# Edge-gated graph convolution with batch norms, followed by a normalised graph convolution

A Trainium2 kernel in raw Bass, and a series of changes to it. Each change is traced through the code, then its result is given.

The kernel runs as a sequence of blocks in which each engine has its own program and named semaphores order them. The first block normalises the node rows, builds tables in DRAM and finds whether the destinations of each group of 1024 edges fit one window of 64 nodes; `when_fits` later picks the short path or the general path over all windows. The edge block gathers source rows, transposes them on PE, adds edge and destination products in the PSUM tiles `ps_tot`, copies them to `tot` on ScalarE and takes batch statistics on VectorE. After a block that turns the statistics into scale and shift, another works on pairs of groups through `pipelined`, where each part of an engine's step has a lag, and sums messages per node with one-hot matmuls. The remaining blocks normalise the nodes, repeat the gather and window sums for the second layer and write the output.

## The inputs

The reference program's inputs, by name, type and shape:

~~~text
x: float32 [3125, 64]
src: int32 [103125]
dst: int32 [103125]
edge_attr_64: float32 [103125, 64]
edge_weight: float32 [103125]
L0_gnn_W_full: float32 [192, 128]
L0_gnn_b_full: float32 [128]
L0_gnn_bn1_g: float32 [128]
L0_gnn_bn1_b: float32 [128]
L0_gnn_bn2_g: float32 [64]
L0_gnn_bn2_b: float32 [64]
L1_gnn_W: float32 [64, 64]
L1_gnn_b: float32 [64]
~~~

## The kernel

This version passes the check below. Parts that the changes do not touch are left out, as marked.

~~~python
import numpy as np
import concourse.bass as bass
from concourse import mybir
from contextlib import ExitStack
P = 128
SLOTS = 8
GROUP = P * SLOTS
HALF = GROUP // 2
WIN = 64
WINB = 128
EPS = 1e-5
CAP = 40.0
def build_gnn(nc, x, src, dst, edge_attr, w_full, b_full, bn1_g, bn1_b, bn2_g, bn2_b, w1, b1, out):
    fp32, i32 = mybir.dt.float32, mybir.dt.int32
    ALU, ACT, AX = mybir.AluOpType, mybir.ActivationFunctionType, mybir.AxisListType
    N, F = x.shape
    E = src.shape[0]
    D = 2 * F
    NG = -(-E // GROUP)
    NFULL = E // GROUP
    TAIL = E - NFULL * GROUP
    PAIRS = NFULL // 2
    assert NFULL % 2 == 0 and 0 < TAIL and NG == NFULL + 1 and NG <= P
    NT = 25
    NP = N // NT
    assert NP * NT == N and NP <= P
    NW, NWB = -(-N // WIN), -(-N // WINB)
    TP, TR = TAIL // SLOTS, TAIL % SLOTS
# ... lines 29 to 40 left out
    h_tab = nc.dram_tensor("h_tab", (N, F), fp32).ap()
    b_tab = nc.dram_tensor("b_tab", (N + WINB, D), fp32).ap()
    total_d = nc.dram_tensor("total_d", (D, NG * GROUP), fp32).ap()
    affine_d = nc.dram_tensor("affine_d", (D, 3), fp32).ap()
    g_tab = nc.dram_tensor("g_tab", (N, F), fp32).ap()
    ctx = ExitStack()
    with ctx:
        def sb(name, shape, dt=fp32, scope=None):
            return (scope or ctx).enter_context(nc.sbuf_tensor(name, shape, dt))
        def psum(name, shape, scope):
            return scope.enter_context(nc.psum_tensor(name, shape, fp32))
        def sem(name):
            return ctx.enter_context(nc.semaphore(name))
        X = sb("X", [NP, NT, F])
        H = sb("H", [NP, NT, F])
# ... lines 56 to 65 left out
        agg2 = sb("agg2", [F, N + WIN])
        stats = sb("stats", [D, n_stats, 6])
        passed = sem("passed")
        def settle(eng):
            eng.sem_inc(passed, 1)
        def when_fits(eng, emit):
            fits = eng.value_load(fits_i[0:1, 0:1], min_val=0, max_val=1)
            with eng.If(fits == 1):
                emit(False)
            with eng.Else():
                emit(True)
        with ExitStack() as st:
            d_rows = sb("d_rows", [NG, GROUP], i32, st)
# ... lines 79 to 81 left out
            HT = sb("HT", [F + 1, NT, NP], fp32, st)
# ... lines 83 to 91 left out
            x_in, d_in, w_in = sem("x_in"), sem("d_in"), sem("w_in")
            consts, dve, act_ln, act_ht = sem("consts"), sem("dve"), sem("act_ln"), sem("act_ht")
            h_ready, ht_ps, b_ps, b_sb = sem("h_ready"), sem("ht_ps"), sem("b_ps"), sem("b_sb")
            spread_ready, spread_ps, tabs_out = sem("spread_ready"), sem("spread_ps"), sem("tabs_out")
            zero_ready, ones_ready = sem("zero_ready"), sem("ones_ready")
            chunks = [(c, min(4, NT - 4 * c)) for c in range(-(-NT // 4))]
            with nc.Block() as block:
                @block.sync
                def _(sp):
                    sp.dma_start(X[:, :, :], x.rearrange("(p t) f -> p t f", t=NT)).then_inc(x_in, 16)
                    sp.dma_start(d_rows[0:NFULL, :], dst[0:NFULL * GROUP].rearrange("(g e) -> g e", e=GROUP)).then_inc(d_in, 16)
                    sp.dma_start(d_rows[NFULL:NG, 0:TAIL], dst[NFULL * GROUP:E].rearrange("(g e) -> g e", g=1)).then_inc(d_in, 16)
                    fill = min(TAIL, GROUP - TAIL)
                    assert TAIL + fill == GROUP
                    sp.dma_start(d_rows[NFULL:NG, TAIL:GROUP], dst[E - fill:E].rearrange("(g e) -> g e", g=1)).then_inc(d_in, 16)
                    sp.dma_start(w_dst[0:F, :], w_full[F:2 * F, :]).then_inc(w_in, 16)
                    sp.dma_start(w_dst[F:F + 1, :], b_full.rearrange("(a f) -> a f", a=1)).then_inc(w_in, 16)
                    sp.dma_start(w_edge[0:F, :], w_full[0:F, :]).then_inc(w_in, 16)
                    sp.dma_start(w_edge[F:D, :], w_full[2 * F:3 * F, :]).then_inc(w_in, 16)
                    sp.wait_ge(zero_ready, 1)
                    sp.dma_start(b_tab[N:N + WINB, :], zero_rows[:, :]).then_inc(tabs_out, 16)
                    sp.wait_ge(h_ready, 1)
                    sp.dma_start(h_tab.rearrange("(p t) f -> p t f", t=NT), H[:, :, :]).then_inc(tabs_out, 16)
                    sp.wait_ge(b_sb, len(chunks))
                    sp.dma_start(b_tab[0:N, :].rearrange("(p t) f -> p t f", t=NT), Brows[:, :, :]).then_inc(tabs_out, 16)
                    sp.wait_ge(tabs_out, 48)
                @block.gpsimd
                def _(pool):
                    nc.gpsimd.memset(zero_rows[:, :], 0.0).then_inc(zero_ready, 1)
                    nc.gpsimd.memset(ident[:, :], 0.0).then_inc(consts, 1)
                    nc.gpsimd.iota(part[:, :], pattern=[[0, 1]], base=0, channel_multiplier=1,
                                   allow_small_or_imprecise_dtypes=True).then_inc(consts, 1)
                    nc.gpsimd.iota(iota_w[:, :], pattern=[[1, WIN]], base=0, channel_multiplier=0,
                                   allow_small_or_imprecise_dtypes=True).then_inc(consts, 1)
                    nc.gpsimd.iota(win_p[:, :], pattern=[[WINB, NWB]], base=0, channel_multiplier=1,
                                   allow_small_or_imprecise_dtypes=True).then_inc(consts, 1)
                    nc.gpsimd.iota(win_c[:, :], pattern=[[WIN, NW]], base=0, channel_multiplier=0,
                                   allow_small_or_imprecise_dtypes=True).then_inc(consts, 1)
                    nc.gpsimd.memset(agg2[:, :], 0.0).then_inc(consts, 1)
                    nc.gpsimd.memset(agg[:, :], 0.0).then_inc(consts, 1)
                    pool.wait_ge(consts, 7)
                    nc.gpsimd.affine_select(out=ident[:, :], in_=ident[:, :], compare_op=ALU.not_equal, fill=1.0,
                                            base=0, pattern=[[-1, P]], channel_multiplier=1).then_inc(consts, 1)
                @block.vector
                def _(v):
                    done = [0]
                    def step(ins):
                        done[0] += 1
                        ins.then_inc(dve, 1)
                        v.wait_ge(dve, done[0])
                    def per_node(k):
                        return row[:, k, :].unsqueeze(2).to_broadcast([NP, NT, F])
                    nc.vector.memset(HT[F:F + 1, :, :], 1.0).then_inc(ones_ready, 1)
                    v.wait_ge(x_in, 16)
                    step(nc.vector.reduce_sum(row[:, 0, :], X[:, :, :], axis=AX.X))
# ... lines 147 to 149 left out
                    step(nc.vector.reduce_sum(row[:, 0, :], sq[:, :, :], axis=AX.X))
                    step(nc.vector.tensor_scalar(row[:, 2, :], row[:, 0, :], 1.0 / F, EPS, ALU.mult, ALU.add))
                    v.wait_ge(act_ln, 1)
                    step(nc.vector.reciprocal(row[:, 3, :], row[:, 1, :]))
                    step(nc.vector.tensor_tensor(sq[:, :, :], H[:, :, :], per_node(3), ALU.mult))
                    nc.vector.tensor_scalar(H[:, :, :], sq[:, :, :], 0.0, None, ALU.max).then_inc(h_ready, 1)
                    v.wait_ge(d_in, 48)
                    step(nc.vector.tensor_reduce(lo_hi[:, 0:1], d_rows[:, :], axis=AX.X, op=ALU.min))
                    step(nc.vector.tensor_reduce(lo_hi[:, 1:2], d_rows[:, :], axis=AX.X, op=ALU.max))
                    step(nc.vector.tensor_tensor(lo_hi[:, 2:3], lo_hi[:, 1:2], lo_hi[:, 0:1], ALU.subtract))
                    nc.vector.tensor_copy(spread[:, 0, :], lo_hi[:, 0:1].to_broadcast([NG, P])).then_inc(spread_ready, 1)
                    nc.vector.tensor_copy(spread[:, 1, :], lo_hi[:, 2:3].to_broadcast([NG, P])).then_inc(spread_ready, 1)
                    v.wait_ge(spread_ps, 2)
                    v.wait_ge(consts, 8)
                    step(nc.vector.tensor_copy(base_bc[:, :], ps_g[:, 0, :]))
                    step(nc.vector.tensor_scalar(base_p[:, :], base_bc[:, :], part[:, 0:1], None, ALU.add))
                    step(nc.vector.tensor_copy(base_i[:, :], base_bc[0:1, :]))
                    step(nc.vector.reduce_max(flag[:, 0:1], ps_g[:, 1, :], axis=AX.X))
                    step(nc.vector.tensor_scalar(flag[:, 1:2], flag[:, 0:1], float(WIN) - 0.5, None, ALU.is_lt))
                    step(nc.vector.tensor_copy(fits_i[:, :], flag[0:1, 1:2]))
                @block.scalar
                def _(a):
                    a.wait_ge(dve, 6)
                    nc.scalar.activation(row[:, 1, :], row[:, 2, :], ACT.Sqrt).then_inc(act_ln, 1)
                    for c, k in chunks:
                        a.wait_ge(ht_ps, c + 1)
                        nc.scalar.activation(HT[0:F, 4 * c:4 * c + k, :], ps_t[c % 2][:, 0:k, :], ACT.Copy).then_inc(act_ht, 1)
                        a.wait_ge(b_ps, c + 1)
                        nc.scalar.activation(Brows[:, 4 * c:4 * c + k, :], ps_b[c % 2][:, 0:k, :], ACT.Copy).then_inc(b_sb, 1)
                @block.tensor
                def _(pe):
                    pe.wait_ge(consts, 8)
                    pe.wait_ge(ones_ready, 1)
                    pe.wait_ge(w_in, 64)
                    pe.wait_ge(h_ready, 1)
                    for c, k in chunks:
                        if c >= 2:
                            pe.wait_ge(act_ht, c - 1)
                        for t in range(k):
                            last = nc.tensor.transpose(ps_t[c % 2][:, t, :], H[:, 4 * c + t, :], ident[0:NP, 0:NP])
                        last.then_inc(ht_ps, 1)
                        pe.wait_ge(act_ht, c + 1)
                        if c >= 2:
                            pe.wait_ge(b_sb, c - 1)
                        for t in range(k):
                            last = nc.tensor.matmul(ps_b[c % 2][:, t, :], HT[:, 4 * c + t, :], w_dst[:, :],
                                                    start=True, stop=True)
                        last.then_inc(b_ps, 1)
                    pe.wait_ge(spread_ready, 2)
                    for k in range(2):
                        nc.tensor.matmul(ps_g[:, k, :], spread[:, k, :], ident[0:NG, 0:NG],
                                         start=True, stop=True).then_inc(spread_ps, 1)
        with ExitStack() as st:
            idx = sb("idx", [P, 2, SLOTS], i32, st)
            Z = sb("Z", [P, 2, SLOTS, D], fp32, st)
            ZT = sb("ZT", [D, 2, HALF], fp32, st)
            d_row = sb("d_row", [P, 2, GROUP], i32, st)
            hot_t = sb("hot_t", [WINB, 2, GROUP], fp32, st)
            B_win = sb("B_win", [WINB, 2, D], fp32, st)
            tot = sb("tot", [D, 2, GROUP], fp32, st)
            ps_z = [psum(f"ps_z{h}", [D, HALF], st) for h in range(2)]
            ps_tot = [[psum(f"ps_tot{u}{h}", [D, HALF], st) for h in range(2)] for u in range(2)]
            idx_in = [sem(f"idx_in{u}") for u in range(2)]
            edge_in = [sem(f"edge_in{u}") for u in range(2)]
# ... lines 214 to 217 left out
            zt_ps, zt_sb, zt_used = sem("zt_ps"), sem("zt_sb"), sem("zt_used")
            hot_ready, win_used, tail_set = sem("hot_ready"), sem("win_used"), sem("tail_set")
            tot_ps, tot_sb, tot_bn = sem("tot_ps"), sem("tot_sb"), sem("tot_bn")
            LEAD = 4
            def groups(eng, group):
                with eng.Fori(0, PAIRS) as i:
                    for u in range(2):
                        group(i, u, 2 * i + u, False)
                group(PAIRS, 0, NFULL, True)
            with nc.Block() as block:
                @block.sync
                def _(sp):
                    def stage(general):
                        def group(i, u, g, tail):
# ... lines 232 to 240 left out
                            else:
                                sp.dma_start(idx[:, u, :], src[ds(e0, GROUP)].rearrange("(p s) -> p s", s=SLOTS)).then_inc(idx_in[u], 16)
                                sp.dma_start(Z[:, u, :, F:D], edge_attr[ds(e0, GROUP), :].rearrange("(p s) f -> p s f", s=SLOTS)).then_inc(edge_in[u], 16)
                            sp.wait_ge(tot_ps, 2 * g + 2)
                            sp.dma_start(d_row[:, u, 0:d_cols], dst[ds(e0, d_cols)].unsqueeze(0).to_broadcast([P, d_cols])).then_inc(drow_in[u], 16)
                            if general:
                                with sp.Fori(0, NWB) as r:
                                    sp.wait_ge(win_used, g * NWB + r + 1)
                                    sp.dma_start(B_win[:, 0, :], b_tab[ds(r * WINB, WINB), :]).then_inc(bwin_in[0], 16)
                            else:
# ... lines 251 to 253 left out
                    when_fits(sp, stage)
                @block.gpsimd
                def _(pool):
                    def group(i, u, g, tail):
                        pool.wait_ge(idx_in[u], 16 * i + (32 if tail else 16))
                        settle(pool)
                        for s in range(SLOTS):
                            pool.indirect_dma_start(Z[:, u, s, 0:F], None, h_tab[:, :],
                                                    bass.IndirectOffsetOnAxis(ap=idx[:, u, s:s + 1], axis=0)).then_inc(gathered[u], 16)
                    groups(pool, group)
                @block.vector
                def _(v):
                    v.sem_inc(tot_bn, LEAD)
                    def stage(general):
                        def hot(scalar, u, place):
                            return nc.vector.tensor_scalar(hot_t[:, place, :], d_row[:, u, :], scalar, None, ALU.is_equal)
                        def group(i, u, g, tail):
# ... lines 271 to 274 left out
                                nc.vector.memset(d_row[:, u, TAIL:GROUP], -1).then_inc(tail_set, 1)
                                v.wait_ge(tail_set, 3)
                            v.wait_ge(drow_in[u], 16 * i + 16)
                            if general:
                                settle(v)
                                with v.Fori(0, NWB) as r:
                                    v.wait_ge(win_used, g * NWB + r + 1)
                                    hot(win_p[:, ds(r, 1)], u, 0).then_inc(hot_ready, 1)
                            else:
                                v.wait_ge(tot_ps, 2 * g + 2)
                                hot(base_p[:, ds(g, 1)], u, u).then_inc(hot_ready, 1)
                            for h in range(2):
                                v.wait_ge(tot_sb, 2 * g + h + 1 + LEAD)
                                half = tot[:, u, h * HALF:(h + 1) * HALF]
                                if tail:
                                    half = half.rearrange("f (s p) -> f s p", p=P)
                                    for first, last, valid, at in tail_parts[h]:
                                        done = nc.vector.bn_stats(stats[:, at, :], half[:, first:last + 1, 0:valid])
                                    done.then_inc(tot_bn, 1)
                                else:
                                    nc.vector.bn_stats(stats[:, 2 * g + h, :], half).then_inc(tot_bn, 1)
                        groups(v, group)
                    when_fits(v, stage)
                @block.scalar
                def _(a):
                    a.sem_inc(tot_sb, LEAD)
                    for u in range(2):
                        a.sem_inc(tot_out[u], 16)
                    def group(i, u, g, tail):
                        for h in range(2):
                            a.wait_ge(zt_ps, 2 * g + h + 1)
                            a.wait_ge(zt_used, 2 * g + h - 1 + LEAD)
                            nc.scalar.activation(ZT[:, h, :], ps_z[h][:, :], ACT.Copy).then_inc(zt_sb, 1)
                        a.wait_ge(tot_out[u], 16 * i + 16)
                        a.wait_ge(tot_bn, 2 * g + 2)
                        for h in range(2):
                            a.wait_ge(tot_ps, 2 * g + h + 1 + LEAD)
                            nc.scalar.activation(tot[:, u, h * HALF:(h + 1) * HALF], ps_tot[u][h][:, :], ACT.Copy).then_inc(tot_sb, 1)
                        a.wait_ge(tot_sb, 2 * g + 2 + LEAD)
                        a.dma_start(total_d[:, ds(g * GROUP, GROUP)], tot[:, u, :]).then_inc(tot_out[u], 16)
                    groups(a, group)
                    a.wait_ge(tot_out[0], 16 * (PAIRS + 2))
                    a.wait_ge(tot_out[1], 16 * (PAIRS + 1))
                @block.tensor
                def _(pe):
                    pe.sem_inc(zt_used, LEAD)
                    pe.sem_inc(tot_ps, LEAD)
                    pe.sem_inc(win_used, 1)
                    def stage(general):
                        def rows_at_dst(u, place, h, stop):
                            edges = hot_t[:, place, :].rearrange("w (p s) -> w s p", s=SLOTS)[:, 4 * h:4 * h + 4, :]
                            return nc.tensor.matmul(ps_tot[u][h][:, :], B_win[:, place, :], edges, start=False, stop=stop)
                        def group(i, u, g, tail):
                            pe.wait_ge(gathered[u], 16 * SLOTS * i + 16 * SLOTS)
                            pe.wait_ge(edge_in[u], 16 * i + (32 if tail else 16))
                            for h in range(2):
                                for s in range(4):
                                    last = nc.tensor.transpose(ps_z[h][:, s * P:(s + 1) * P], Z[:, u, 4 * h + s, :], ident[:, :])
                                last.then_inc(zt_ps, 1)
                            for h in range(2):
                                pe.wait_ge(zt_sb, 2 * g + h + 1)
                                pe.wait_ge(tot_sb, 2 * g + h + 1)
                                nc.tensor.matmul(ps_tot[u][h][:, :], w_edge[:, :], ZT[:, h, :], start=True, stop=False).then_inc(zt_used, 1)
                            if general:
                                settle(pe)
                                with pe.Fori(0, NWB) as r:
                                    pe.wait_ge(hot_ready, g * NWB + r + 1)
                                    pe.wait_ge(bwin_in[0], 16 * (g * NWB + r) + 16)
                                    rows_at_dst(u, 0, 0, False)
                                    rows_at_dst(u, 0, 1, False).then_inc(win_used, 1)
                                pe.wait_ge(win_used, g * NWB + NWB + 1)
                                pe.sem_inc(tot_ps, 2)
                            else:
                                pe.wait_ge(hot_ready, g + 1)
                                pe.wait_ge(bwin_in[u], 16 * i + 16)
                                for h in range(2):
                                    rows_at_dst(u, u, h, True).then_inc(tot_ps, 1)
                        groups(pe, group)
                    when_fits(pe, stage)
        filt, core = sb("filt", [P, 3]), sb("core", [P, 3])
        with ExitStack() as st:
            mv = sb("mv", [D, 2], fp32, st)
            gb = sb("gb", [D, 2], fp32, st)
            tmp = sb("tmp", [D, 4], fp32, st)
            aff = sb("aff", [D, 3], fp32, st)
            gb_in, bn, rt, aff_out, aff_in = sem("gb_in"), sem("bn"), sem("rt"), sem("aff_out"), sem("aff_in")
            with nc.Block() as block:
                @block.sync
                def _(sp):
                    sp.dma_start(gb[:, 0:1], bn1_g.rearrange("(f a) -> f a", a=1)).then_inc(gb_in, 16)
                    sp.dma_start(gb[:, 1:2], bn1_b.rearrange("(f a) -> f a", a=1)).then_inc(gb_in, 16)
                    sp.wait_ge(bn, 8)
                    sp.dma_start(affine_d[:, :], aff[:, :]).then_inc(aff_out, 16)
                    sp.wait_ge(aff_out, 16)
                    for k in range(2):
                        sp.dma_start(filt[k * F:(k + 1) * F, :], affine_d[0:F, :]).then_inc(aff_in, 16)
                        sp.dma_start(core[k * F:(k + 1) * F, :], affine_d[F:D, :]).then_inc(aff_in, 16)
                    sp.wait_ge(aff_in, 64)
                @block.vector
                def _(v):
                    def step(n, ins):
                        ins.then_inc(bn, 1)
                        v.wait_ge(bn, n)
                    step(1, nc.vector.bn_aggr(mv[:, :], stats[:, :, :].rearrange("f k s -> f (k s)")))
                    step(2, nc.vector.tensor_scalar(tmp[:, 0:1], mv[:, 1:2], EPS, None, ALU.add))
                    v.wait_ge(rt, 1)
                    step(3, nc.vector.reciprocal(tmp[:, 2:3], tmp[:, 1:2]))
                    v.wait_ge(gb_in, 32)
                    step(4, nc.vector.tensor_tensor(aff[:, 0:1], tmp[:, 2:3], gb[:, 0:1], ALU.mult))
                    step(5, nc.vector.tensor_tensor(tmp[:, 3:4], mv[:, 0:1], aff[:, 0:1], ALU.mult))
                    step(6, nc.vector.tensor_tensor(aff[:, 1:2], gb[:, 1:2], tmp[:, 3:4], ALU.subtract))
                    step(7, nc.vector.tensor_scalar(aff[0:F, 0:2], aff[0:F, 0:2], -1.0, None, ALU.mult))
                    step(8, nc.vector.tensor_scalar(aff[:, 2:3], aff[:, 1:2], -1.0, CAP, ALU.mult, ALU.add))
                @block.scalar
                def _(a):
                    a.wait_ge(bn, 2)
                    nc.scalar.activation(tmp[:, 1:2], tmp[:, 0:1], ACT.Sqrt).then_inc(rt, 1)
        class WindowSums:
# ... lines 393 to 405 left out
            def start_tensor(self, pe):
                pe.sem_inc(self.summed, 2)
            def load_dst(self, sp, u, g, tail):
                e0 = g * GROUP
                sp.wait_ge(self.d_used, g + 1)
                if tail:
                    sp.wait_ge(self.d_set, 1)
                    sp.dma_start(self.d_e[0:TP, u, :], dst[e0:e0 + TP * SLOTS].rearrange("(p s) -> p s", s=SLOTS)).then_inc(self.d_in[u], 16)
                    sp.dma_start(self.d_e[TP:TP + 1, u, 0:TR], dst[e0 + TP * SLOTS:E].rearrange("(p s) -> p s", p=1)).then_inc(self.d_in[u], 16)
                else:
                    sp.dma_start(self.d_e[:, u, :], dst[ds(e0, GROUP)].rearrange("(p s) -> p s", s=SLOTS)).then_inc(self.d_in[u], 16)
# ... lines 417 to 433 left out
            def adds_fit(self, v, u, g):
                first = v.value_load(base_i[0:1, ds(g, 1)], min_val=0, max_val=N - 1)
                v.wait_ge(self.summed, g + 3)
                v.wait_ge(self.added, g + 2)
                window = self.into[:, ds(first, WIN)]
                nc.vector.tensor_tensor(window, window, self.ps[u][:, :], ALU.add).then_inc(self.added, 1)
            def all_windows(self, v, i, u, g, tail):
                self.dst_arrived(v, i, u, g, tail)
                settle(v)
                with v.Fori(0, NW) as r:
                    k = g * NW + r
                    v.wait_ge(self.added, k + 2)
                    self.one_hot(v, u, 0, win_c[:, ds(r, 1)], k).then_inc(self.hot_ready, 1)
                    v.wait_ge(self.summed, k + 3)
                    window = self.into[:, ds(r * WIN, WIN)]
                    nc.vector.tensor_tensor(window, window, self.ps[0][:, :], ALU.add).then_inc(self.added, 1)
                v.sem_inc(self.d_used, 1)
            def products(self, pe, general, lhs, g, u):
                def tiles(place):
                    for s in range(SLOTS):
                        last = nc.tensor.matmul(self.ps[place][:, :], lhs(s), self.hot[:, place, s, :],
                                                start=(s == 0), stop=(s == SLOTS - 1))
                    return last
                if general:
                    settle(pe)
                    with pe.Fori(0, NW) as r:
                        pe.wait_ge(self.hot_ready, g * NW + r + 1)
                        pe.wait_ge(self.added, g * NW + r + 2)
                        tiles(0).then_inc(self.summed, 1)
                else:
                    pe.wait_ge(self.hot_ready, g + 1)
                    pe.wait_ge(self.added, g + 1)
                    tiles(u).then_inc(self.summed, 1)
        with ExitStack() as st:
            W2 = [P, 2, 2, HALF]
            Ft, Ct = sb("Ft", W2, fp32, st), sb("Ct", W2, fp32, st)
            low_f, low_c = sb("low_f", W2, fp32, st), sb("low_c", W2, fp32, st)
# ... lines 471 to 480 left out
            msg_ps, msg_sb, ones_set = sem("msg_ps"), sem("msg_sb"), sem("ones_set")
            def pipelined(eng, parts):
                def step(parity, half, k_of):
                    for fn, lag in parts:
                        b = (parity - lag) % 2
                        fn(half + (parity - lag - b) // 2, b, k_of - lag, 2)
                for k in range(2):
                    for fn, lag in parts:
                        if k >= lag:
                            fn((k - lag) // 2, (k - lag) % 2, k - lag, 2)
                with eng.Fori(1, PAIRS // 2) as j:
                    for parity in range(2):
                        step(parity, j, 2 * j + parity)
                for k in range(PAIRS, PAIRS + 3):
                    for fn, lag in parts:
                        if k - lag <= PAIRS:
                            fn((k - lag) // 2, (k - lag) % 2, k - lag, 2 if k - lag < PAIRS else 1)
            assert PAIRS % 2 == 0 and PAIRS >= 4
            with nc.Block() as block:
                @block.sync
                def _(sp):
                    def load(n, b, k, nu):
                        sp.wait_ge(y_r, k + 1)
                        for tile, f0 in ((Ft, 0), (Ct, F)):
                            for h in range(2):
                                from_ = total_d[f0:f0 + F, ds(k * (2 * GROUP), nu * GROUP)].rearrange("f (u h e) -> f h u e", u=nu, h=2)
                                sp.dma_start(tile[h * F:(h + 1) * F, b, 0:nu, :], from_[:, h, :, :]).then_inc(total_in[b], 16)
                    def load_dst(n, b, k, nu):
                        for u in range(nu):
                            sums.load_dst(sp, u, 2 * k + u, nu == 1)
                    pipelined(sp, [(load, 0), (load_dst, 1)])
                @block.vector
                def _(v):
                    v.sem_inc(y_r, 2)
                    v.sem_inc(soft_r, 2)
                    sums.start_vector(v)
                    def stage(general):
                        def affine(n, b, k, nu):
                            v.wait_ge(total_in[b], 64 * n + 64)
                            v.wait_ge(exp_c, k + 1)
                            v.wait_ge(soft_r, k + 1)
                            nc.vector.tensor_scalar(low_f[:, b, 0:nu, :], Ft[:, b, 0:nu, :], filt[:, 0:1], filt[:, 2:3],
                                                    ALU.mult, ALU.min).then_inc(low_f_r, 1)
                            nc.vector.tensor_scalar(low_c[:, b, 0:nu, :], Ct[:, b, 0:nu, :], core[:, 0:1], core[:, 2:3],
                                                    ALU.mult, ALU.min).then_inc(low_c_r, 1)
                            nc.vector.tensor_scalar(y[:, b, 0:nu, :], Ct[:, b, 0:nu, :], core[:, 0:1], core[:, 1:2],
                                                    ALU.mult, ALU.add).then_inc(y_r, 1)
                        def hots(n, b, k, nu):
                            if not general:
                                for u in range(nu):
                                    sums.hots_fit(v, k, u, 2 * k + u, nu == 1)
                        def softplus(n, b, k, nu):
                            v.wait_ge(ln_c, k + 1)
                            v.wait_ge(y_r, k + 3)
                            nc.vector.tensor_tensor(soft[:, b, 0:nu, :], y[:, b, 0:nu, :], soft[:, b, 0:nu, :],
                                                    ALU.max).then_inc(soft_r, 1)
                        def add(n, b, k, nu):
                            for u in range(nu):
                                if general:
                                    sums.all_windows(v, k, u, 2 * k + u, nu == 1)
                                else:
                                    sums.adds_fit(v, u, 2 * k + u)
                        pipelined(v, [(add, 2), (affine, 0), (softplus, 1), (hots, 1)])
                    when_fits(v, stage)
                @block.scalar
                def _(a):
                    a.sem_inc(exp_c, 2)
                    a.sem_inc(msg_sb, 2)
                    def functions(n, b, k, nu):
                        at = (slice(None), b, slice(0, nu), slice(None))
                        a.wait_ge(low_f_r, k + 1)
                        a.wait_ge(msg_t_r, k + 1)
                        nc.scalar.activation(sig[at], low_f[at], ACT.Exp, bias=filt[:, 1:2]).then_inc(exp_f, 1)
                        a.wait_ge(low_c_r, k + 1)
                        nc.scalar.activation(soft[at], low_c[at], ACT.Exp, bias=core[:, 1:2]).then_inc(exp_c, 1)
# ... lines 556 to 560 left out
                        nc.scalar.activation(sig[at], sig[at], ACT.Exp, scale=-1.0).then_inc(sig_r, 1)
                    def by_edge(n, b, k, nu):
                        for u in range(nu):
                            a.wait_ge(msg_ps, 2 * k + u + 5)
                            nc.scalar.activation(msg[:, u, :, 0:F].rearrange("p (h c) f -> p c h f", h=2),
                                                 ps_m[u][:, :, :].rearrange("p c (h f) -> p c h f", h=2), ACT.Copy).then_inc(msg_sb, 1)
                    pipelined(a, [(functions, 0), (by_edge, 1)])
                @block.gpsimd
                def _(pool):
                    pool.sem_inc(msg_t_r, 2)
                    nc.gpsimd.memset(msg[:, :, :, F:F + 1], 1.0).then_inc(ones_set, 1)
                    def multiply(n, b, k, nu):
                        at = (slice(None), b, slice(0, nu), slice(None))
                        pool.wait_ge(sig_r, k + 1)
                        pool.wait_ge(soft_r, k + 3)
                        pool.wait_ge(msg_ps, 2 * k + 2)
                        nc.gpsimd.tensor_tensor(msg_t[at], sig[at], soft[at], ALU.mult).then_inc(msg_t_r, 1)
                    pipelined(pool, [(multiply, 0)])
                @block.tensor
                def _(pe):
                    pe.sem_inc(msg_ps, 4)
                    sums.start_tensor(pe)
                    def stage(general):
                        pe.wait_ge(ones_set, 1)
                        def pair(n, b, k, nu):
                            pe.wait_ge(msg_t_r, k + 3)
                            for u in range(nu):
                                pe.wait_ge(msg_sb, 2 * k + u + 1)
                                for c in range(4):
                                    last = nc.tensor.transpose(ps_m[u][:, c, :], msg_t[:, b, u, c * P:(c + 1) * P], ident[:, :])
                                last.then_inc(msg_ps, 1)
                            for u in range(nu):
                                pe.wait_ge(msg_sb, 2 * k + u + 3)
                                sums.products(pe, general, lambda s: msg[:, u, s, :], 2 * k + u, u)
                        pipelined(pe, [(pair, 0)])
                    when_fits(pe, stage)
        dis = sb("dis", [NP, NT])
        out_b = sb("out_b", [NP, NT, F])
        with ExitStack() as st:
            U = sb("U", [F + 1, N], fp32, st)
            V = sb("V", [NP, NT, F + 1], fp32, st)
# ... lines 602 to 608 left out
            NSTAT = -(-N // 512)
# ... lines 610 to 617 left out
                def _(sp):
                    sp.dma_start(gb2[:, 0:1], bn2_g.rearrange("(f a) -> f a", a=1)).then_inc(p_in, 16)
                    sp.dma_start(gb2[:, 1:2], bn2_b.rearrange("(f a) -> f a", a=1)).then_inc(p_in, 16)
                    sp.dma_start(b1_bc[:, :], b1.unsqueeze(0).to_broadcast([NP, F])).then_inc(p_in, 16)
                    sp.wait_ge(g_ready, 1)
                    sp.dma_start(g_tab.rearrange("(p t) f -> p t f", t=NT), T2[:, :, :]).then_inc(g_out, 16)
                    sp.wait_ge(g_out, 16)
# ... lines 625 to 627 left out
                    def step(ins):
                        done[0] += 1
                        ins.then_inc(nd, 1)
                        v.wait_ge(nd, done[0])
# ... lines 632 to 673 left out
                def _(a):
                    a.wait_ge(nd, 5)
                    nc.scalar.activation(mv2[:, 3:4], mv2[:, 2:3], ACT.Sqrt).then_inc(na, 1)
                    for c, k in vchunks:
                        a.wait_ge(v_ps, c + 1)
                        nc.scalar.activation(V[:, 7 * c:7 * c + k, :], ps_v[c][:, 0:k, :], ACT.Copy).then_inc(v_sb, 1)
                    a.wait_ge(nd, 12)
                    nc.scalar.activation(T2[:, :, :], T2[:, :, :], ACT.Exp).then_inc(na, 1)
                    a.wait_ge(na, 2)
                    nc.scalar.activation(T2[:, :, :], T2[:, :, :], ACT.Ln, bias=1.0).then_inc(na, 1)
                    a.wait_ge(nd, 13)
                    nc.scalar.activation(nrow[:, 2, :], nrow[:, 0, :], ACT.Sqrt).then_inc(na, 1)
                    a.wait_ge(nd, 24)
                    nc.scalar.activation(nrow[:, 4, :], nrow[:, 3, :], ACT.Sqrt).then_inc(na, 1)
                @block.tensor
                def _(pe):
                    pe.wait_ge(nd, 10)
                    nodes = U[:, :].rearrange("f (p t) -> f t p", t=NT)
                    for c, k in vchunks:
                        for t in range(k):
                            last = nc.tensor.transpose(ps_v[c][:, t, :], nodes[:, 7 * c + t, :], ident[0:F + 1, 0:F + 1])
                        last.then_inc(v_ps, 1)
        with ExitStack() as st:
            idx2 = sb("idx2", [P, 2, SLOTS], i32, st)
            R = sb("R", [P, 2, SLOTS, F], fp32, st)
# ... lines 699 to 702 left out
            with nc.Block() as block:
                @block.sync
                def _(sp):
                    def group(i, u, g, tail):
                        e0 = g * GROUP
                        sp.wait_ge(rows_used, g + 1)
                        if tail:
                            sp.wait_ge(idx2_set, 1)
                            sp.dma_start(idx2[0:TP, u, :], src[e0:e0 + TP * SLOTS].rearrange("(p s) -> p s", s=SLOTS)).then_inc(idx2_in[u], 16)
                            sp.dma_start(idx2[TP:TP + 1, u, 0:TR], src[e0 + TP * SLOTS:E].rearrange("(p s) -> p s", p=1)).then_inc(idx2_in[u], 16)
                        else:
                            sp.dma_start(idx2[:, u, :], src[ds(e0, GROUP)].rearrange("(p s) -> p s", s=SLOTS)).then_inc(idx2_in[u], 16)
                        sums.load_dst(sp, u, g, tail)
                    groups(sp, group)
                @block.gpsimd
                def _(pool):
                    def group(i, u, g, tail):
                        pool.wait_ge(idx2_in[u], 16 * i + (32 if tail else 16))
                        settle(pool)
                        for s in range(SLOTS):
                            pool.indirect_dma_start(R[:, u, s, :], None, g_tab[:, :],
                                                    bass.IndirectOffsetOnAxis(ap=idx2[:, u, s:s + 1], axis=0)).then_inc(rows_in[u], 16)
                    groups(pool, group)
                @block.vector
                def _(v):
                    sums.start_vector(v)
                    def stage(general):
                        def group(i, u, g, tail):
                            if tail:
                                v.wait_ge(rows_used, g + 1)
                                nc.vector.memset(idx2[:, u, :], 0).then_inc(idx2_set, 1)
                            if general:
                                sums.all_windows(v, i, u, g, tail)
                            else:
                                sums.hots_fit(v, i, u, g, tail)
                                sums.adds_fit(v, u, g)
                        groups(v, group)
                    when_fits(v, stage)
                @block.tensor
                def _(pe):
                    pe.sem_inc(rows_used, 2)
                    sums.start_tensor(pe)
                    def stage(general):
                        def group(i, u, g, tail):
                            pe.wait_ge(rows_in[u], 16 * SLOTS * i + 16 * SLOTS)
                            sums.products(pe, general, lambda s: R[:, u, s, :], g, u)
                            pe.wait_ge(sums.summed, (g * NW + NW if general else g + 1) + 2)
                            pe.sem_inc(rows_used, 1)
                        groups(pe, group)
                    when_fits(pe, stage)
        with ExitStack() as st:
            W1 = sb("W1", [F, F], fp32, st)
            O = sb("O", [NP, NT, F], fp32, st)
# ... lines 756 to 759 left out
            with nc.Block() as block:
                @block.sync
                def _(sp):
                    sp.dma_start(W1[:, :], w1[:, :]).then_inc(w1_in, 16)
                    sp.wait_ge(o_sb, len(ochunks))
                    sp.dma_start(out.rearrange("(p t) f -> p t f", t=NT), O[:, :, :]).then_inc(stored, 16)
                    sp.wait_ge(stored, 16)
                @block.vector
                def _(v):
                    for c, k in ochunks:
                        at = (slice(None), slice(8 * c, 8 * c + k), slice(None))
                        v.wait_ge(o_ps, c + 1)
                        nc.vector.tensor_tensor(O[at], ps_o[c][:, 0:k, :],
                                                dis[:, 8 * c:8 * c + k].unsqueeze(2).to_broadcast([NP, k, F]), ALU.mult).then_inc(o_mul, 1)
                        v.wait_ge(o_mul, c + 1)
                        nc.vector.tensor_tensor(O[at], O[at], out_b[at], ALU.add).then_inc(o_sb, 1)
                @block.tensor
                def _(pe):
                    pe.wait_ge(w1_in, 16)
                    nodes = agg2[:, 0:N].rearrange("f (p t) -> f t p", t=NT)
                    for c, k in ochunks:
                        for t in range(k):
                            last = nc.tensor.matmul(ps_o[c][:, t, :], nodes[:, 8 * c + t, :], W1[:, :], start=True, stop=True)
                        last.then_inc(o_ps, 1)
INPUTS = ["x", "src", "dst", "edge_attr_64", "L0_gnn_W_full", "L0_gnn_b_full", "L0_gnn_bn1_g", "L0_gnn_bn1_b",
          "L0_gnn_bn2_g", "L0_gnn_bn2_b", "L1_gnn_W", "L1_gnn_b"]
def kernel(**inputs):
# ... lines 787 to 790 left out
    args = [nc.dram_tensor(k, v.shape, mybir.dt.from_np(v.dtype), kind="ExternalInput").ap() for k, v in arrays.items()]
    result = nc.dram_tensor("out_0", inputs["x"].shape, mybir.dt.float32, kind="ExternalOutput").ap()
# ... lines 793 to 796 left out
~~~

## The check

Each version is built for the chip and then run in the instruction-level simulator with its race detector on. The run must end, and the outputs must be finite and agree with the reference within bounds. A version can fail by a data race (a PSUM bank conflict among them), a semaphore race, a deadlock, NaN or inf, wrong values, a read of memory that it has not written, or a refusal by the build. The simulator fills memory that was never written with NaN and refuses most reads of bytes that still belong to an earlier tile.

## Change 1, to the kernel above

~~~diff
--- before.py
+++ after.py
@@ -505,10 +505,9 @@
                             for h in range(2):
                                 from_ = total_d[f0:f0 + F, ds(k * (2 * GROUP), nu * GROUP)].rearrange("f (u h e) -> f h u e", u=nu, h=2)
                                 sp.dma_start(tile[h * F:(h + 1) * F, b, 0:nu, :], from_[:, h, :, :]).then_inc(total_in[b], 16)
-                    def load_dst(n, b, k, nu):
                         for u in range(nu):
                             sums.load_dst(sp, u, 2 * k + u, nu == 1)
-                    pipelined(sp, [(load, 0), (load_dst, 1)])
+                    pipelined(sp, [(load, 0)])
                 @block.vector
                 def _(v):
                     v.sem_inc(y_r, 2)
@@ -525,7 +524,6 @@
                                                     ALU.mult, ALU.min).then_inc(low_c_r, 1)
                             nc.vector.tensor_scalar(y[:, b, 0:nu, :], Ct[:, b, 0:nu, :], core[:, 0:1], core[:, 1:2],
                                                     ALU.mult, ALU.add).then_inc(y_r, 1)
-                        def hots(n, b, k, nu):
                             if not general:
                                 for u in range(nu):
                                     sums.hots_fit(v, k, u, 2 * k + u, nu == 1)
@@ -540,7 +538,7 @@
                                     sums.all_windows(v, k, u, 2 * k + u, nu == 1)
                                 else:
                                     sums.adds_fit(v, u, 2 * k + u)
-                        pipelined(v, [(add, 2), (affine, 0), (softplus, 1), (hots, 1)])
+                        pipelined(v, [(add, 2), (affine, 0), (softplus, 1)])
                     when_fits(v, stage)
                 @block.scalar
                 def _(a):
~~~

The change folds `load_dst` into `load` and `hots` into `affine`, so both run for pair k at lag 0 instead of lag 1. Two things are to be checked: whether `sums.hots_fit` can get its place in `sums.hot` without needing a `softplus` that VectorE issues after it, and whether `d_used` can reach the count `sums.load_dst` awaits without a load that `sp` issues later.

PE reads `self.hot[:, place, s, :]` in `tiles(u)`, so groups 0 and 2 share place 0. `pe.sem_inc(self.summed, 2)` gives 2, and the tiles of group 0 add the third count, so place 0 is free for group 2 when `summed` is 3. `affine` for pair 1 now fills the places of groups 2 and 3, and `pipelined` issues it before `softplus` for pair 0, which has lag 1.

The circle closes in the path where windows fit. VectorE stands in `affine` for pair 1 with `summed` at 2. PE's tiles of group 0 lie behind `pe.wait_ge(msg_t_r, k + 3)`, which has 2 and needs 3. GpSimd's `multiply` for pair 0 would add that count, but waits for `soft_r` at 3 and finds 2. The missing count is `softplus` for pair 0, behind the `affine` in which VectorE is held.

For `d_used`, group g reuses `self.d_e[:, u, :]` of group g - 2, whose loads `sp` issued earlier. No later load is needed there; `sp` only stops behind VectorE.

Verdict: it deadlocks.

Result: the version deadlocked.

~~~text
DeadlockException: Deadlock detected!
simulate(): machine quiescent with 9 timeline(s) still parked — deadlock:
  Core 0: PE waits for PL, PL waits for DVE, DVE waits for PE.
  The program has branches, so an instruction said to be still to come may never run.
  Core 0: PE is stuck at I-2301 (EventSemaphore, just before kernel.py:588): msg_t_r (Sem162) is 2 and must be >= 3. PL I-2242 (TensorTensor, kernel.py:575) would add 1, but comes 1 instruction after I-2241, where PL is stuck; 4 more instructions would add to it.
  Core 0: PL is stuck at I-2241 (EventSemaphore, just before kernel.py:575): soft_r (Sem161) is 2 and must be >= 3. DVE I-1429 (TensorTensor, kernel.py:533) would add 1, but comes 8 instructions after I-1417, where DVE is stuck; 9 more instructions would add to it.
[cut]
~~~

## Change 2, to the kernel above

~~~diff
--- before.py
+++ after.py
@@ -284,15 +284,14 @@
                                 v.wait_ge(tot_ps, 2 * g + 2)
                                 hot(base_p[:, ds(g, 1)], u, u).then_inc(hot_ready, 1)
                             for h in range(2):
-                                v.wait_ge(tot_sb, 2 * g + h + 1 + LEAD)
-                                half = tot[:, u, h * HALF:(h + 1) * HALF]
+                                v.wait_ge(tot_ps, 2 * g + h + 1 + LEAD)
                                 if tail:
-                                    half = half.rearrange("f (s p) -> f s p", p=P)
+                                    half = ps_tot[u][h][:, :].rearrange("f (s p) -> f s p", p=P)
                                     for first, last, valid, at in tail_parts[h]:
                                         done = nc.vector.bn_stats(stats[:, at, :], half[:, first:last + 1, 0:valid])
                                     done.then_inc(tot_bn, 1)
                                 else:
-                                    nc.vector.bn_stats(stats[:, 2 * g + h, :], half).then_inc(tot_bn, 1)
+                                    nc.vector.bn_stats(stats[:, 2 * g + h, :], ps_tot[u][h][:, :]).then_inc(tot_bn, 1)
                         groups(v, group)
                     when_fits(v, stage)
                 @block.scalar
@@ -306,7 +305,6 @@
                             a.wait_ge(zt_used, 2 * g + h - 1 + LEAD)
                             nc.scalar.activation(ZT[:, h, :], ps_z[h][:, :], ACT.Copy).then_inc(zt_sb, 1)
                         a.wait_ge(tot_out[u], 16 * i + 16)
-                        a.wait_ge(tot_bn, 2 * g + 2)
                         for h in range(2):
                             a.wait_ge(tot_ps, 2 * g + h + 1 + LEAD)
                             nc.scalar.activation(tot[:, u, h * HALF:(h + 1) * HALF], ps_tot[u][h][:, :], ACT.Copy).then_inc(tot_sb, 1)
~~~

The change makes every `bn_stats` of the edge block read `ps_tot` after a wait on `tot_ps`, and drops ScalarE's wait on `tot_bn`. Two things are to be checked: whether PE's next `start=True` matmul into `ps_tot[u][h]` is ordered after the `bn_stats` that reads it, and whether VectorE's read of a `ps_tot` bank is safe beside ScalarE's copy out of the same bank.

PE next writes `ps_tot[u][h]` with `start=True` in group g + 2. In group g + 1 it has waited for that group's `hot_ready`, and VectorE issues that one-hot after both `bn_stats` of group g. VectorE's queue is strict FIFO, so the reads are over before PE overwrites the tile. The first place holds.

`ps_tot[u][h]` is `[D, HALF]`, 512 fp32 values or 2 KiB per partition, which is one whole bank. ScalarE's copy out of it waits for `tot_ps` at 2 * g + h + 1 + LEAD, and `bn_stats` now waits for the same count of the same semaphore. For g = 0 and h = 0, where windows fit, both are released at 5: the 4 of LEAD and PE's first increment. VectorE has lost its wait on `tot_sb` and ScalarE its wait on `tot_bn`, so neither waits for the other.

The Trainium skill ("PSUM — Partial Sum Buffer") states that two engines on one bank and quadrant collide, reads against reads included, and that the reads return wrong data. Here both engines read the bank of `ps_tot[0][0]` unordered.

Verdict: it fails with a data race.

Result: the version failed with a data race.

~~~text
PsumBankConflict: PSUM bank conflict (core 0): DVE READ(ps_tot00) and the earlier Activation READ(ps_tot00) both use PSUM bank 2, partitions 0-31, and nothing orders them: the earlier instruction is Activation instruction #18 and engine DVE is only synchronized with Activation instructions through #17. Two engines may not access one 2048-byte PSUM bank within the same 32-partition quadrant at the same time, reads included and whether or not their bytes overlap (here partitions 0-127 on Activation and 0-127 on DVE): the bank is one single-ported RAM per partition and the hardware does not arbitrate. On trn2 the NEFF runs to completion and NRT reports TRAINIUM_NC_ERROR_TYPE_PSUM_COLLISION (NRT_EXEC_COMPLETED_WITH_ERR, code 1004), a colliding read can return corrupted data and a colliding Activation or DVE write is mostly dropped; measured for every pairing of a PE write, an Activation read or write and a DVE read or write in one block, clean across quadrants and across banks. Order the two with a semaphore wait, or put them on different banks. (neuron-cc's scheduler fences such pairs, in a pass concourse does not run; Tile serializes the accesses to each PSUM bank.)
[cut]
~~~

## Change 3, to the kernel above

~~~diff
--- before.py
+++ after.py
@@ -292,7 +292,7 @@
                                         done = nc.vector.bn_stats(stats[:, at, :], half[:, first:last + 1, 0:valid])
                                     done.then_inc(tot_bn, 1)
                                 else:
-                                    nc.vector.bn_stats(stats[:, 2 * g + h, :], half).then_inc(tot_bn, 1)
+                                    nc.vector.bn_stats(stats[:, 2 * g + h, :], ps_tot[u][h][:, :]).then_inc(tot_bn, 1)
                         groups(v, group)
                     when_fits(v, stage)
                 @block.scalar
~~~

The change makes `bn_stats` of the full groups read `ps_tot[u][h]` instead of `tot`, with all waits and the tail's reads left as they were. Two things are to be checked: whether PE's next `start=True` matmul into `ps_tot[u][h]` is ordered after that `bn_stats`, and whether the wait on `tot_sb` keeps `bn_stats` off the bank until ScalarE's copy of that half is done.

`ps_tot[u][h]` of group g is written again in group g + 2. PE's wait there, `pe.wait_ge(tot_sb, 2 * g + h + 1)`, covers ScalarE's copy of half h of group g, not the `bn_stats` of group g. One group earlier, though, PE waited for `hot_ready` of group g + 1: at g + 2 where windows fit, from (g + 1) * NWB + 1 upward in the general path. VectorE issues that one-hot after both `bn_stats` of group g. The Trainium skill ("VectorE: DVE Perf Modes") places the next op after the former has consumed its last input, so the one-hot's increment shows that the reads are over. PE's matmul follows them.

`v.wait_ge(tot_sb, 2 * g + h + 1 + LEAD)` stands unchanged before `bn_stats`. ScalarE gives 4 at the start and adds one per half, so this count includes the copy of half h of group g. Each half is 512 fp32 values, one 2 KiB bank, so ScalarE's copy of half 1 beside `bn_stats` of half 0 is in another bank. ScalarE returns to the bank only after PE has refilled it in group g + 2.

Verdict: it passes the check.

Result: the version passed the check.

## Change 4, to the kernel above

~~~diff
--- before.py
+++ after.py
@@ -306,7 +306,6 @@
                             a.wait_ge(zt_used, 2 * g + h - 1 + LEAD)
                             nc.scalar.activation(ZT[:, h, :], ps_z[h][:, :], ACT.Copy).then_inc(zt_sb, 1)
                         a.wait_ge(tot_out[u], 16 * i + 16)
-                        a.wait_ge(tot_bn, 2 * g + 2)
                         for h in range(2):
                             a.wait_ge(tot_ps, 2 * g + h + 1 + LEAD)
                             nc.scalar.activation(tot[:, u, h * HALF:(h + 1) * HALF], ps_tot[u][h][:, :], ACT.Copy).then_inc(tot_sb, 1)
~~~

The change removes ScalarE's wait on `tot_bn` before it copies a group's sums into `tot[:, u, :]`. Two things are to be checked: whether the remaining wait on `tot_ps`, through `hot_ready` and VectorE's program order, places the copy after the `bn_stats` that read `tot[:, u, :]` two groups earlier, and whether the same order holds in the general path, where `pe.sem_inc` raises `tot_ps`.

Before group g's copy, VectorE last read `tot[:, u, :]` in `bn_stats` of group g - 2. ScalarE's copy still waits for `tot_ps` at 2 * g + h + 1 + LEAD. The start gives 4 and each group adds 2, so groups before g reach only 2 * g + 4, and the next increment belongs to group g. Where windows fit it is attached to `rows_at_dst(u, u, h, True)`, behind `pe.wait_ge(hot_ready, g + 1)`. VectorE's one-hot of group g comes after `bn_stats` of groups g - 2 and g - 1 in its strict FIFO queue, so the old reads are over before the copy starts.

In the general path `pe.sem_inc(tot_ps, 2)` stands behind `pe.wait_ge(win_used, g * NWB + NWB + 1)`. That count needs the 1 from the start and all NWB increments of group g, each attached to a matmul behind `hot_ready` at g * NWB + r + 1. VectorE enters that group's `Fori` after `bn_stats` of group g - 1. The same reads precede the increment, and `tot_out[u]` still orders the copy after the store of `tot[:, u, :]`.

Verdict: it passes the check.

Result: the version passed the check.

## Change 5, to the kernel above

~~~diff
--- before.py
+++ after.py
@@ -160,7 +160,7 @@
                     nc.vector.tensor_copy(spread[:, 0, :], lo_hi[:, 0:1].to_broadcast([NG, P])).then_inc(spread_ready, 1)
                     nc.vector.tensor_copy(spread[:, 1, :], lo_hi[:, 2:3].to_broadcast([NG, P])).then_inc(spread_ready, 1)
                     v.wait_ge(spread_ps, 2)
-                    v.wait_ge(consts, 8)
+                    v.wait_ge(consts, 3)
                     step(nc.vector.tensor_copy(base_bc[:, :], ps_g[:, 0, :]))
                     step(nc.vector.tensor_scalar(base_p[:, :], base_bc[:, :], part[:, 0:1], None, ALU.add))
                     step(nc.vector.tensor_copy(base_i[:, :], base_bc[0:1, :]))
~~~

The change lowers VectorE's wait on `consts` from 8 to 3 ahead of the steps that form `base_bc`, `base_p` and `base_i`. Two things are to be checked: whether the waits on `spread_ps` and `consts` together guarantee that `part` is written before `base_p` is computed, and whether VectorE's later uses of `win_p`, `win_c`, `iota_w`, `agg` and `agg2` are ordered after GpSimd's writes.

`part` is written by the second GpSimd instruction that adds to `consts`; the eighth is `affine_select` on `ident`, behind `pool.wait_ge(consts, 7)`. VectorE's steps stand behind `v.wait_ge(spread_ps, 2)`. Both increments of `spread_ps` come from PE's matmuls into `ps_g`, and PE's program begins with `pe.wait_ge(consts, 8)`. The semaphore gets exactly eight increments, so PE passes that line only when all eight instructions have completed. When VectorE sees `spread_ps` at 2, `consts` is 8 already and `part` is written. The wait for 3 asks for less than is known.

`win_p`, `win_c`, `iota_w`, `agg2` and `agg` are five of the seven instructions counted before `affine_select`. VectorE reads `win_p` in `hot(win_p[:, ds(r, 1)], u, 0)` and `win_c` in `all_windows`, and the window sums add into `self.into` there; these lines belong to later blocks. VectorE enters those blocks after passing `spread_ps` at 2 in this one. Through PE's wait at 8, GpSimd's writes of all five tiles are ahead of every such use.

Verdict: it passes the check.

Result: the version passed the check.

## Change 6, on top of change 3

~~~diff
--- before.py
+++ after.py
@@ -306,7 +306,6 @@
                             a.wait_ge(zt_used, 2 * g + h - 1 + LEAD)
                             nc.scalar.activation(ZT[:, h, :], ps_z[h][:, :], ACT.Copy).then_inc(zt_sb, 1)
                         a.wait_ge(tot_out[u], 16 * i + 16)
-                        a.wait_ge(tot_bn, 2 * g + 2)
                         for h in range(2):
                             a.wait_ge(tot_ps, 2 * g + h + 1 + LEAD)
                             nc.scalar.activation(tot[:, u, h * HALF:(h + 1) * HALF], ps_tot[u][h][:, :], ACT.Copy).then_inc(tot_sb, 1)
~~~

The change removes ScalarE's wait on `tot_bn` before its copies into `tot`, in the version whose full groups run `bn_stats` on `ps_tot`. Two things are to be checked: whether PE's next `start=True` matmul into `ps_tot[u][h]` is ordered after the `bn_stats` that reads it, and whether no `bn_stats` still needs `tot[:, u, :]` when ScalarE overwrites it.

In group g + 2 PE issues `start=True` into the `ps_tot[u][h]` that `bn_stats` of group g reads. PE has by then finished group g + 1, whose `rows_at_dst` matmuls wait for that group's `hot_ready`. VectorE issues this one-hot behind both `bn_stats` of group g, in a strict FIFO queue where an op starts after the former's last input is consumed. The chain runs from `bn_stats` to `hot_ready` to PE and does not pass through `tot_bn`. `bn_stats` itself waits for `tot_sb` at 2 * g + h + 1 + LEAD, so ScalarE's copy out of the same bank is done before it reads.

`tot[:, u, :]` has two kinds of reader left. The store to `total_d` adds 16 to `tot_out[u]`, which starts at 16, and `a.wait_ge(tot_out[u], 16 * i + 16)` holds the copy of pair i until the stores of all earlier pairs have landed. The tail's `bn_stats` reads `half` of group NFULL, with u = 0, after that group's own copies. `groups` calls the tail last, so ScalarE overwrites `tot[:, 0, :]` no more.

Verdict: it passes the check.

Result: the version passed the check.

## Change 7, to the kernel above

~~~diff
--- before.py
+++ after.py
@@ -455,7 +455,6 @@
                                                 start=(s == 0), stop=(s == SLOTS - 1))
                     return last
                 if general:
-                    settle(pe)
                     with pe.Fori(0, NW) as r:
                         pe.wait_ge(self.hot_ready, g * NW + r + 1)
                         pe.wait_ge(self.added, g * NW + r + 2)
@@ -505,10 +504,9 @@
                             for h in range(2):
                                 from_ = total_d[f0:f0 + F, ds(k * (2 * GROUP), nu * GROUP)].rearrange("f (u h e) -> f h u e", u=nu, h=2)
                                 sp.dma_start(tile[h * F:(h + 1) * F, b, 0:nu, :], from_[:, h, :, :]).then_inc(total_in[b], 16)
-                    def load_dst(n, b, k, nu):
                         for u in range(nu):
                             sums.load_dst(sp, u, 2 * k + u, nu == 1)
-                    pipelined(sp, [(load, 0), (load_dst, 1)])
+                    pipelined(sp, [(load, 0)])
                 @block.vector
                 def _(v):
                     v.sem_inc(y_r, 2)
~~~

The change drops `settle(pe)` before the general loop in `products`, and folds `load_dst` into `load` at lag 0. Two things are to be checked: whether PE's waits on `msg_sb` and `rows_in` ahead of that `Fori` hold for the matmuls inside it, and whether `d_used` can reach the count `sums.load_dst` awaits without a load that `sp` issues after it.

`settle(pe)` is `eng.sem_inc(passed, 1)`: it adds one count and waits for nothing. `pe.wait_ge(msg_sb, 2 * k + u + 3)` stands in PE's own program ahead of `products`. With 2 from the start it needs 2 * k + u + 1 copies, so `msg[:, u, s, :]` is complete. `pe.wait_ge(rows_in[u], 16 * SLOTS * i + 16 * SLOTS)` likewise counts all eight gathers of each group with that `u` up to this one. MATMULs start and complete in program order, so every trip's matmuls follow the wait ahead of the loop, and each trip still has its own waits on `hot_ready` and `added`.

Group g reuses `self.d_e[:, u, :]` of group g - 2, in pair k - 1, whose loads `sp` issued in the previous call. Where windows fit, VectorE uses that group in `hots` for k - 1, after `affine` for k and `softplus` for k - 1. `affine` needs the four loads into `total_in[b]`, which `load` issues before `load_dst`. In the general path the use is `add` for k - 1, ahead of `affine` for k + 1. Neither needs the next `load`.

Verdict: it passes the check.

Result: the version passed the check.
